# A change to a kernel

A Trainium2 kernel in raw Bass for eight cores. Each change is traced through the code before it is run; then its result is given, and at the end why.

## The inputs

From the reference program:

~~~python
kernel_name = 'mk_prb_d1_jaxref_2048_5848e3'
def setup_inputs(seed: int = 0):
    np.random.seed(seed)
    _w = jnp.asarray
    def _L0_attn_setup():
        import jax, jax.numpy as jnp
        import numpy as np
        HIDDEN = 2048
        NUM_HEADS = 16
        HEAD_DIM = HIDDEN // NUM_HEADS
        SCALE = HEAD_DIM ** (-0.5)
        key = jax.random.key(seed)
        ks = jax.random.split(key, 5)
        B, S = (2, 2048)
        init = HIDDEN ** (-0.5)
        return {'hidden_states': jax.random.normal(ks[0], (B, S, HIDDEN), dtype=jnp.float32), 'Wq': jax.random.normal(ks[1], (HIDDEN, HIDDEN), dtype=jnp.float32) * init, 'Wk': jax.random.normal(ks[2], (HIDDEN, HIDDEN), dtype=jnp.float32) * init, 'Wv': jax.random.normal(ks[3], (HIDDEN, HIDDEN), dtype=jnp.float32) * init, 'Wo': jax.random.normal(ks[4], (HIDDEN, HIDDEN), dtype=jnp.float32) * init}
    _L0_attn_in = _L0_attn_setup()
    def _L0_ffn_setup():
        import jax, jax.numpy as jnp
        import numpy as np
        B_, S, D = (4, 4096, 2048)
        OUT = 2048
        E, R = (8, 16)
        ALPHA = 32.0
        SCALING = ALPHA / R
        key = jax.random.key(seed)
        ks = jax.random.split(key, 6)
        x = jax.random.normal(ks[0], (B_, S, D), dtype=jnp.float32)
        W_base = jax.random.normal(ks[1], (OUT, D), dtype=jnp.float32) * D ** (-0.5)
        b_base = jax.random.normal(ks[2], (OUT,), dtype=jnp.float32) * 0.01
        router_W = jax.random.normal(ks[3], (E, D), dtype=jnp.float32) * D ** (-0.5)
        A = jax.random.normal(ks[4], (E, R, D), dtype=jnp.float32) * D ** (-0.5)
        Bw = jax.random.normal(ks[5], (E, OUT, R), dtype=jnp.float32) * 0.02
        return {'x': x, 'W_base': W_base, 'b_base': b_base, 'router_W': router_W, 'A': A, 'Bw': Bw}
    _L0_ffn_in = _L0_ffn_setup()
    _d = {
        "L0_attn_hidden_states": _L0_attn_in["hidden_states"],
        "L0_attn_Wq": _L0_attn_in["Wq"],
        "L0_attn_Wk": _L0_attn_in["Wk"],
        "L0_attn_Wv": _L0_attn_in["Wv"],
        "L0_attn_Wo": _L0_attn_in["Wo"],
        "L0_ffn_W_base": _L0_ffn_in["W_base"],
        "L0_ffn_b_base": _L0_ffn_in["b_base"],
        "L0_ffn_router_W": _L0_ffn_in["router_W"],
        "L0_ffn_A": _L0_ffn_in["A"],
        "L0_ffn_Bw": _L0_ffn_in["Bw"],
    }
    _x0 = _d["L0_attn_hidden_states"]
    _d["L0_attn_hidden_states"] = jax.random.normal(jax.random.fold_in(jax.random.key(seed), 1), (4, 2048, 2048), dtype=_x0.dtype)
    del _x0
    return _d
~~~

## The kernel

This version passes the check below. Parts that the changes do not touch are left out, as marked.

~~~python
import numpy as np
import ml_dtypes
import concourse.bass as bass
import concourse.mybir as mybir
from contextlib import ExitStack
from concourse.bass_utils import run_bass_kernel_spmd
F32 = mybir.dt.float32
BF16 = mybir.dt.bfloat16
AF = mybir.ActivationFunctionType
ALU = mybir.AluOpType
AX = mybir.AxisListType
D = 2048
S = 2048
SO = 1024
H = 16
E = 8
R = 16
NC_ = 16
TW = 256
NX = S // TW
XT = NC_ * TW
NT = S // 128
ER = E * R
AW = ER + E
WC = NC_ * 128
SCALE = 128.0 ** -0.5
SHIFT = -24.0
EPS = 1e-5
LAG = 3
NP = 5
PRO = (("V", 0), ("V", 1), ("V", 2), ("V", 3), ("K", 0), ("Q", 0), ("V", 4), ("V", 5), ("V", 6), ("V", 7), ("K", 1),
       ("Q", 1), ("V", 8), ("V", 9), ("V", 10), ("V", 11), ("K", 2), ("V", 12), ("V", 13), ("V", 14), ("K", 3),
       ("V", 15))
def pro_evicted(m):
    n = sum(kind == "V" for kind, _ in PRO[:m + 1])
    return n, m + 1 - n
def slot_units(h):
    if h < 15:
        units = [("K", s, 16) for s in range(4)] + [("Q", s, 16) for s in range(2)]
        if h < 12:
            units += [("V", 4 * (h % 4) + i, 16) for i in range(4)]
        return units
    return [("A", t, 4) for t in range(8)] + [("B", 0, 16), ("T", 0, 2), ("B", 1, 16)]
def ticks_after(h, t):
    total = sum(u[2] for u in slot_units(h))
    steps = 15 if 12 <= h < 15 else 16
    return min(total, -(-total * (t + 1) // steps))
def units_ending(h, t):
    out, at = [], 0
    before = ticks_after(h, t - 1) if t > 0 else 0
    for i, u in enumerate(slot_units(h)):
        at += u[2]
        if before < at <= ticks_after(h, t):
            out.append(i)
    return out
UNITS_BEFORE = [sum(10 if k < 12 else 6 for k in range(h)) for h in range(16)]
def turn(h, t):
    return 16 * h + t + max(h - 1, 0) + (1 if h >= 1 and t >= 2 else 0)
def sum_turn(h):
    return 16 * (h + 1) + 2 + h if h < 15 else turn(15, 15) + 1
def build():
    nc = bass.Bass("TRN2", target_bir_lowering=False)
    x_d = nc.dram_tensor("x", [NX, 128, NC_, TW], F32, kind="ExternalInput").ap()
    wq_d = nc.dram_tensor("wq", [H, 128, WC], F32, kind="ExternalInput").ap()
    wk_d = nc.dram_tensor("wk", [H, 128, WC], F32, kind="ExternalInput").ap()
    wv_d = nc.dram_tensor("wv", [4, 4, 128, WC], F32, kind="ExternalInput").ap()
    wo_d = nc.dram_tensor("wo", [NC_, 128, WC], F32, kind="ExternalInput").ap()
    wb_d = nc.dram_tensor("wb", [NC_, 128, WC], F32, kind="ExternalInput").ap()
    aw_d = nc.dram_tensor("aw", [128, NC_ * AW], F32, kind="ExternalInput").ap()
    bw_d = nc.dram_tensor("bw", [ER, D], F32, kind="ExternalInput").ap()
    bb_d = nc.dram_tensor("bb", [128, NC_], F32, kind="ExternalInput").ap()
    eye_d = nc.dram_tensor("eye", [128, 128], BF16, kind="ExternalInput").ap()
    y_d = nc.dram_tensor("y", [D, SO], F32, kind="ExternalOutput").ap()
    with ExitStack() as top:
        EC = top.enter_context
        def sb(name, shape, dt):
            return EC(nc.sbuf_tensor(name, shape, dt))
        xn_s = sb("xn_s", [128, NX * XT], BF16)
        attn_s = sb("attn_s", [128, H * SO], BF16)
        v_s = sb("v_s", [128, 2 * NT * 512], BF16)
        w_s = sb("w_s", [128, 8 * WC], BF16)
        k_s = sb("k_s", [128, 2 * S], BF16)
        q_s = sb("q_s", [128, 2 * SO], BF16)
        p_s = sb("p_s", [128, NP * SO], BF16)
        sum_s = sb("sum_s", [128, 2 * SO], BF16)
        rec_s = sb("rec_s", [128, SO], F32)
        aw_s = sb("aw_s", [128, NC_ * AW], BF16)
        bw_s = sb("bw_s", [ER, D], BF16)
        hm_s = sb("hm_s", [128, SO], BF16)
        ht_s = sb("ht_s", [128, SO], BF16)
        eye_s = sb("eye_s", [128, 128], BF16)
        mean_s = sb("mean_s", [128, 128], BF16)
        ones_s = sb("ones_s", [128, 128], BF16)
        comb_s = sb("comb_s", [128, 128], F32)
        r_s = sb("r_s", [128, NT], F32)
        warm_s = sb("warm_s", [128, 1], F32)
        bb_s = sb("bb_s", [128, NC_], F32)
        mx_s = sb("mx_s", [128, 8], F32)
        mk_s = sb("mk_s", [128, 8 * E], F32)
        c_s = sb("c_s", [128, 3], F32)
        sq_s = attn_s[:, 0:2 * XT]
        scr = attn_s[:, 2 * XT:2 * XT + 16 * TW]
        mp_s = scr[:, 0:2 * TW].bitcast(F32)
        sp_s = scr[:, 2 * TW:4 * TW].bitcast(F32)
        ln_s = scr[:, 4 * TW:6 * TW].bitcast(F32)
        mb_s = scr[:, 6 * TW:8 * TW]
        rb_s = scr[:, 8 * TW:16 * TW]
        stg_s = v_s[:, 0:NT * 512].bitcast(F32)
        P0 = EC(nc.psum_tensor("P0", [128, 1024], F32))
        P1 = EC(nc.psum_tensor("P1", [128, 1024], F32))
        PAV = EC(nc.psum_tensor("PAV", [128, 1024], F32))
        PPJ = EC(nc.psum_tensor("PPJ", [128, 1024], F32))
        PS = (P0, P1)
        def bank(b):
            return (P0, P1, PAV, PPJ)[b // 2][:, (b % 2) * 512:(b % 2 + 1) * 512]
        def sem(name):
            return EC(nc.semaphore(name))
        d_x = [sem(f"d_x{i}") for i in range(2 * NX)]
        d_wv = [sem(f"d_wv{i}") for i in range(4)]
        d_wk = [sem(f"d_wk{i}") for i in range(2)]
        d_wq = [sem(f"d_wq{i}") for i in range(2)]
        d_wo = [sem(f"d_wo{i}") for i in range(8)]
        d_xr = [sem(f"d_xr{i}") for i in range(4)]
        d_y = [sem(f"d_y{i}") for i in range(4)]
        d_aw, d_bw, d_bb, d_eye = (sem(n) for n in ("d_aw", "d_bw", "d_bb", "d_eye"))
        s_const, s_mp, s_mean, s_cen, s_sp, s_r, s_kq, s_xn, s_ev, s_rt, s_coll, s_norm, s_y = (
            sem(n) for n in ("s_const", "s_mp", "s_mean", "s_cen", "s_sp", "s_r", "s_kq", "s_xn", "s_ev", "s_rt",
                             "s_coll", "s_norm", "s_y"))
        a_warm, a_sq, a_ln, a_rstd, a_ev, a_turn, a_rec = (
            sem(n) for n in ("a_warm", "a_sq", "a_ln", "a_rstd", "a_ev", "a_turn", "a_rec"))
        t_m1, t_m2, t_s1, t_s2, t_r, t_pro, t_unit, t_sc, t_av, t_sum, t_base, t_y = (
            sem(n) for n in ("t_m1", "t_m2", "t_s1", "t_s2", "t_r", "t_pro", "t_unit", "t_sc", "t_av", "t_sum",
                             "t_base", "t_y"))
        xn4 = xn_s[:].rearrange("p (t c k) -> p t c k", c=NC_, k=TW)
        def xslice(c, s):
            return xn4[:, 2 * s:2 * s + 2, c, :]
        def xtok(c, t):
            o = (t // 2) * XT + c * TW + (t % 2) * 128
            return xn_s[:, o:o + 128]
        def two(ap):
            return ap.rearrange("p (a b) -> p a b", b=TW)
        def wslot(i):
            return w_s[:, i * WC:(i + 1) * WC]
        def wk(h, c):
            return wslot(4 + 2 * (h % 2))[:, c * 128:(c + 1) * 128]
        def wq(h, c):
            return wslot(5 + 2 * (h % 2))[:, c * 128:(c + 1) * 128]
        def wv(c):
            return w_s[:, c * 512:(c + 1) * 512]
        def kbuf(h):
            return k_s[:, (h % 2) * S:(h % 2 + 1) * S]
        def qbuf(h):
            return q_s[:, (h % 2) * SO:(h % 2 + 1) * SO]
        def vbuf(g, t):
            o = ((g % 2) * NT + t) * 512
            return v_s[:, o:o + 512]
        def pbuf(i):
            return p_s[:, (i % NP) * SO:(i % NP + 1) * SO]
        def sumbuf(h):
            return sum_s[:, (h % 2) * SO:(h % 2 + 1) * SO]
        def ybank(u):
            return bank(((7, 6), (0, 1), (2, 3), (4, 5))[u // 2 % 4][u % 2])
        def xres(u):
            return stg_s[:, (u % 4) * 512:(u % 4 + 1) * 512]
        def yout(u):
            return stg_s[:, (4 + u % 4) * 512:(5 + u % 4) * 512]
        block = EC(nc.Block())
        @block.sync
        def _(e):
            e.dma_start(out=eye_s[:], in_=eye_d).then_inc(d_eye, 16)
            e.dma_start(out=bb_s[:], in_=bb_d).then_inc(d_bb, 16)
            for u in range(32):
                j, s = u // 2, u % 2
                if u == 0:
                    e.wait_ge(t_av, 16 * 12)
                if u >= 4:
                    e.wait_ge(s_y, u - 3)
                e.dma_start(out=two(xres(u)), in_=x_d[2 * s:2 * s + 2, :, j, :].rearrange("t p k -> p t k")
                            ).then_inc(d_xr[u % 4], 16)
        @block.gpsimd
        def _(e):
            def load_x(i):
                for half in range(2):
                    o = i * XT + half * (XT // 2)
                    e.dma_start(out=xn_s[:, o:o + XT // 2].rearrange("p (c k) -> p c k", k=TW),
                                in_=x_d[i, :, half * 8:half * 8 + 8, :]).then_inc(d_x[2 * i + half], 16)
            def load_wv(g):
                for part in range(4):
                    e.dma_start(out=wslot(part), in_=wv_d[g, part]).then_inc(d_wv[part], 16)
            def load_wkq(h):
                e.dma_start(out=wslot(4 + 2 * (h % 2)), in_=wk_d[h]).then_inc(d_wk[h % 2], 16)
                e.dma_start(out=wslot(5 + 2 * (h % 2)), in_=wq_d[h]).then_inc(d_wq[h % 2], 16)
            def load_wo(n):
                src = (wb_d, wo_d)[n % 2][n // 2]
                e.dma_start(out=wslot(n % 8), in_=src).then_inc(d_wo[n % 8], 16)
            load_x(0)
            load_x(1)
            load_wv(0)
            load_wkq(0)
            for i in range(2, NX):
                load_x(i)
            load_wkq(1)
            e.dma_start(out=bw_s[:], in_=bw_d).then_inc(d_bw, 16)
            e.dma_start(out=aw_s[:], in_=aw_d).then_inc(d_aw, 16)
            e.wait_ge(t_pro, len(PRO))
            load_wv(1)
            for h in range(2, H):
                if h >= 3:
# ... lines 209 to 228 left out
        def _(e):
            e.memset(mean_s[:], 1.0 / D)
            e.memset(ones_s[:], 1.0)
            e.memset(comb_s[:], 1.0 / 32)
            e.memset(c_s[:, 0:1], SHIFT)
            e.memset(c_s[:, 1:2], EPS)
            e.memset(c_s[:, 2:3], 0.0).then_inc(s_const, 1)
            def xchunks(i, half):
                o = i * XT + half * (XT // 2)
                return xn_s[:, o:o + XT // 2].rearrange("p (c k) -> p c k", k=TW)
            def rows(buf, i):
                return buf[:, i * TW:(i + 1) * TW].unsqueeze(1).to_broadcast([128, NC_ // 2, TW])
            def mean_parts(i):
                e.wait_ge(t_m1, i + 1)
                if i >= 1:
                    e.wait_ge(t_m2, i)
                e.tensor_copy(mp_s, bank(0)[:, 0:TW]).then_inc(s_mp, 1)
            def centre(i):
                e.wait_ge(t_m2, i + 1)
                if i >= 2:
                    e.wait_ge(s_cen, 2 * i - 2)
                e.tensor_copy(mb_s[:, (i % 2) * TW:(i % 2 + 1) * TW], bank(1)[:, 0:TW]).then_inc(s_mean, 1)
                e.wait_ge(s_mean, i + 1)
                for half in range(2):
                    e.tensor_sub(xchunks(i, half), xchunks(i, half), rows(mb_s, i % 2)).then_inc(s_cen, 1)
            def square_parts(i):
                e.wait_ge(t_s1, i + 1)
                if i >= 1:
                    e.wait_ge(t_s2, i)
                e.tensor_copy(sp_s, bank(2)[:, 0:TW]).then_inc(s_sp, 1)
            def by_token(i):
                e.wait_ge(t_r, i + 1)
                e.tensor_copy(r_s[:, 2 * i:2 * i + 2], bank(3)[:, TW:TW + 2]).then_inc(s_r, 1)
            def evict_kq(kind, s):
                m = PRO.index((kind, s))
                e.wait_ge(t_pro, m + 1)
                e.wait_ge(a_rstd, 2 * s + 2)
                dst = kbuf(0) if kind == "K" else qbuf(0)
                e.tensor_mul(dst[:, s * 512:(s + 1) * 512], bank(4 + m % 4), rb_s[:, s * 512:(s + 1) * 512]
                             ).then_inc(s_kq, 1)
            def scale(i):
                e.wait_ge(t_pro, (6, 6, 12, 12, 17, 17, 22, 22)[i])
                e.wait_ge(a_rstd, i + 1)
                e.wait_ge(a_sq, 2 * i + 2)
                e.wait_ge(s_cen, 2 * i + 2)
                for half in range(2):
                    e.tensor_mul(xchunks(i, half), xchunks(i, half), rows(rb_s, i)).then_inc(s_xn, 1)
            mean_parts(0)
            centre(0)
            mean_parts(1)
            centre(1)
            square_parts(0)
            square_parts(1)
            by_token(0)
            by_token(1)
            mean_parts(2)
            evict_kq("K", 0)
            centre(2)
            evict_kq("Q", 0)
            mean_parts(3)
            square_parts(2)
            centre(3)
            scale(0)
            by_token(2)
            mean_parts(4)
            scale(1)
            square_parts(3)
            centre(4)
            mean_parts(5)
            by_token(3)
            evict_kq("K", 1)
            centre(5)
            square_parts(4)
            mean_parts(6)
            evict_kq("Q", 1)
            centre(6)
            scale(2)
            by_token(4)
            scale(3)
            square_parts(5)
            mean_parts(7)
            centre(7)
            by_token(5)
            square_parts(6)
            square_parts(7)
            evict_kq("K", 2)
            by_token(6)
            scale(4)
            scale(5)
            by_token(7)
            evict_kq("K", 3)
            scale(6)
            scale(7)
            def collapse(g):
                h, t = g // 16, g % 16
                e.wait_ge(a_turn, turn(h, t) + 1)
                if t == 0:
                    if h >= 2:
                        e.wait_ge(t_sum, h - 1)
                    e.tensor_copy(sumbuf(h), pbuf(g)).then_inc(s_coll, 1)
                else:
                    e.wait_ge(s_coll, g)
                    e.tensor_add(sumbuf(h), sumbuf(h), pbuf(g)).then_inc(s_coll, 1)
            def normalise(h):
                e.wait_ge(a_rec, h + 1)
                e.wait_ge(t_av, 16 * (h + 1))
                e.tensor_mul(attn_s[:, h * SO:(h + 1) * SO], PAV[:], rec_s[:]).then_inc(s_norm, 1)
            def evict(h, i):
                kind, idx, _ = slot_units(h)[i]
# ... lines 338 to 375 left out
            for u in range(31):
# ... lines 377 to 381 left out
                e.scalar_tensor_tensor(yout(u), ybank(u), bb_s[:, j:j + 1], xres(u),
                                       ALU.add, ALU.add).then_inc(s_y, 1)
            for half in range(2):
                part = slice(half * TW, (half + 1) * TW)
                e.wait_ge(t_y, 32 + half)
                if half == 0:
                    e.wait_ge(d_xr[3], 16 * 8)
                    e.wait_ge(d_y[3], 16 * 7)
                e.scalar_tensor_tensor(yout(31)[:, part], ybank(31 + half)[:, 0:TW], bb_s[:, 15:16],
                                       xres(31)[:, part], ALU.add, ALU.add).then_inc(s_y, 1)
        @block.scalar
        def _(e):
            e.wait_ge(s_const, 1)
            e.activation(warm_s[:], c_s[:, 2:3], AF.Exp, bias=c_s[:, 2:3]).then_inc(a_warm, 1)
            def square(i):
                for half in range(2):
                    e.wait_ge(s_cen, 2 * i + half + 1)
                    if i >= 2:
                        e.wait_ge(t_s1, i - 1)
                    o, q = i * XT + half * (XT // 2), (i % 2) * XT + half * (XT // 2)
                    e.activation(sq_s[:, q:q + XT // 2], xn_s[:, o:o + XT // 2], AF.Square,
                                 bias=c_s[:, 2:3]).then_inc(a_sq, 1)
            def rstd(i):
                e.wait_ge(t_s2, i + 1)
                if i >= 1:
                    e.wait_ge(a_rstd, i)
                e.activation(ln_s, bank(3)[:, 0:TW], AF.Ln, bias=c_s[:, 1:2]).then_inc(a_ln, 1)
                e.wait_ge(a_ln, i + 1)
                e.activation(rb_s[:, i * TW:(i + 1) * TW], ln_s, AF.Exp, bias=c_s[:, 2:3],
                             scale=-0.5).then_inc(a_rstd, 1)
            def evict_v(*tiles):
                for t in tiles:
                    m = PRO.index(("V", t))
                    e.wait_ge(t_pro, m + 1)
                    e.wait_ge(s_r, t // 2 + 1)
                    e.activation(vbuf(0, t), bank(4 + m % 4), AF.Copy, scale=r_s[:, t:t + 1]).then_inc(a_ev, 1)
            square(0)
            square(1)
            rstd(0)
            rstd(1)
            evict_v(0, 1, 2, 3)
            square(2)
            rstd(2)
            square(3)
            evict_v(4, 5)
            rstd(3)
            square(4)
            evict_v(6, 7)
            rstd(4)
            square(5)
            evict_v(8)
            square(6)
            rstd(5)
            evict_v(9, 10)
            square(7)
            rstd(6)
            evict_v(11)
            rstd(7)
            evict_v(12, 13, 14, 15)
            def recip(h):
                e.wait_ge(t_sum, h + 1)
                if h >= 1:
                    e.wait_ge(s_norm, h)
                e.activation(rec_s[:], PS[sum_turn(h) % 2][:], AF.Ln, bias=c_s[:, 2:3]).then_inc(a_turn, 1)
                e.wait_ge(a_turn, sum_turn(h) + 1)
                e.activation(rec_s[:], rec_s[:], AF.Exp, bias=c_s[:, 2:3], scale=-1.0).then_inc(a_rec, 1)
            for h in range(H):
                for t in range(16):
                    g = 16 * h + t
                    e.wait_ge(t_sc, g + 1)
                    if g >= NP:
                        e.wait_ge(t_av, g - NP + 1)
                        e.wait_ge(s_coll, g - NP + 1)
                    e.activation(pbuf(g), PS[turn(h, t) % 2][:], AF.Exp, bias=c_s[:, 0:1],
                                 scale=SCALE).then_inc(a_turn, 1)
                    if h >= 1 and t == 1:
                        recip(h - 1)
            recip(15)
            for u in range(31):
                j, s = u // 2, u % 2
                e.wait_ge(s_y, u + 1)
                e.dma_start(out=y_d[j * 128:(j + 1) * 128, s * 512:(s + 1) * 512], in_=yout(u)
                            ).then_inc(d_y[u % 4], 16)
            for half in range(2):
                o = SO - 2 * TW + half * TW
                e.wait_ge(s_y, 32 + half)
                e.dma_start(out=y_d[15 * 128:16 * 128, o:o + TW], in_=yout(31)[:, half * TW:(half + 1) * TW]
                            ).then_inc(d_y[3], 16)
            for i in range(4):
                e.wait_ge(d_y[i], 16 * (9 if i == 3 else 8))
        @block.tensor
        def _(e):
            e.wait_ge(s_const, 1)
            def quarter(out, c):
                return out[32 * (c % 4):32 * (c % 4) + 32, 0:TW]
            def mean_parts(i):
                if i >= 1:
                    e.wait_ge(s_mp, i)
                for c in range(NC_):
                    if c % 8 == 0:
                        e.wait_ge(d_x[2 * i + c // 8], 16)
                    last = e.matmul(quarter(bank(0), c), lhsT=mean_s[:, 0:32], rhs=xn4[:, i, c, :],
                                    start=(c < 4), stop=(c >= NC_ - 4), tile_position=(0, 32 * (c % 4)))
                last.then_inc(t_m1, 1)
            def mean(i):
                e.wait_ge(s_mp, i + 1)
                if i >= 1:
                    e.wait_ge(s_mean, i)
                e.matmul(bank(1)[:, 0:TW], lhsT=comb_s[:], rhs=mp_s, start=True, stop=True).then_inc(t_m2, 1)
            def square_parts(i):
                if i >= 1:
                    e.wait_ge(s_sp, i)
                for c in range(NC_):
                    if c % 8 == 0:
                        e.wait_ge(a_sq, 2 * i + c // 8 + 1)
                    o = (i % 2) * XT + c * TW
                    last = e.matmul(quarter(bank(2), c), lhsT=mean_s[:, 0:32], rhs=sq_s[:, o:o + TW],
                                    start=(c < 4), stop=(c >= NC_ - 4), tile_position=(0, 32 * (c % 4)))
                last.then_inc(t_s1, 1)
            def variance(i):
                e.wait_ge(s_sp, i + 1)
                if i >= 1:
                    e.wait_ge(a_ln, i)
                    e.wait_ge(s_r, i)
                e.matmul(bank(3)[:, 0:TW], lhsT=comb_s[:], rhs=sp_s, start=True, stop=True).then_inc(t_s2, 1)
            def by_token(i):
                e.wait_ge(a_rstd, i + 1)
                for k in range(2):
                    o = i * TW + k * 128
                    last = e.matmul(bank(3)[:, TW + k:TW + k + 1], lhsT=rb_s[0:1, o:o + 128], rhs=ones_s[0:1, 0:1],
                                    start=True, stop=True)
                last.then_inc(t_r, 1)
            def pro_bank(m):
                if m >= 4:
                    v, kq = pro_evicted(m - 4)
                    if PRO[m - 4][0] == "V":
                        e.wait_ge(a_ev, v)
                    else:
                        e.wait_ge(s_kq, kq)
                return bank(4 + m % 4)
            def pro_v(t):
                out = pro_bank(PRO.index(("V", t)))
                for c in range(NC_):
                    if c % 8 == 0:
                        e.wait_ge(s_cen, 2 * (t // 2) + c // 8 + 1)
                    last = e.matmul(out, lhsT=xtok(c, t), rhs=wv(c), start=(c == 0), stop=(c == NC_ - 1))
                    if c == NC_ - 1:
                        last.then_inc(t_pro, 1)
                    if c == 7:
                        yield
            def pro_kq(kind, s):
                out = pro_bank(PRO.index((kind, s)))
                e.wait_ge(s_cen, 4 * s + 4)
                w = wk if kind == "K" else wq
                for c in range(NC_):
                    last = e.matmul(two(out), lhsT=w(0, c), rhs=xslice(c, s), start=(c == 0), stop=(c == NC_ - 1))
                    if c == NC_ - 1:
                        last.then_inc(t_pro, 1)
                    if c == 7:
                        yield
            def both(unit):
                for _ in unit:
                    pass
# ... lines 545 to 571 left out
            e.wait_ge(d_wq[0], 16)
            unit = pro_kq("Q", 0)
            next(unit)
            mean(2)
            both(unit)
            unit = pro_v(4)
            next(unit)
            mean_parts(3)
            both(unit)
            square_parts(2)
            mean(3)
            unit = pro_v(5)
            next(unit)
            variance(2)
            both(unit)
            unit = pro_v(6)
            next(unit)
            by_token(2)
            mean_parts(4)
            both(unit)
            unit = pro_v(7)
            next(unit)
            square_parts(3)
            mean(4)
            both(unit)
            variance(3)
            mean_parts(5)
            both(pro_kq("K", 1))
            by_token(3)
            mean(5)
            unit = pro_kq("Q", 1)
            next(unit)
            square_parts(4)
            mean_parts(6)
            both(unit)
            variance(4)
            mean(6)
            both(pro_v(8))
            by_token(4)
            unit = pro_v(9)
            next(unit)
            square_parts(5)
            mean_parts(7)
            both(unit)
            variance(5)
            mean(7)
            both(pro_v(10))
            by_token(5)
            square_parts(6)
            unit = pro_v(11)
            next(unit)
            variance(6)
            both(unit)
            unit = pro_kq("K", 2)
            next(unit)
            square_parts(7)
            both(unit)
            unit = pro_v(12)
            next(unit)
            by_token(6)
            both(unit)
            variance(7)
            both(pro_v(13))
            by_token(7)
            both(pro_v(14))
            both(pro_kq("K", 3))
            both(pro_v(15))
            def base(j, s, out):
                n = 2 * j
                e.wait_ge(d_wo[n % 8], 16 * (n // 8 + 1))
                for c in range(NC_):
                    last = e.matmul(two(out), lhsT=wslot(n % 8)[:, c * 128:(c + 1) * 128], rhs=xslice(c, s),
                                    start=(c == 0), stop=False)
                    if c == NC_ - 1 and s == 1:
                        last.then_inc(t_base, 1)
                    yield
            def fill(h):
                for i, (kind, idx, _) in enumerate(slot_units(h)):
                    n = UNITS_BEFORE[h] + (8 if kind == "T" else i)
                    if kind == "B":
                        e.wait_ge(s_ev, UNITS_BEFORE[15] + 8 + idx)
                        yield from base(0, idx, ybank(idx))
                        continue
                    out = bank(6 + n % 2)
                    if n < 2:
                        e.wait_ge(a_ev, pro_evicted(len(PRO) - 4 + n)[0])
                    else:
                        e.wait_ge(s_ev, n - 1)
# ... lines 660 to 698 left out
                    if kind == "T":
                        e.wait_ge(d_eye, 16)
                        e.wait_ge(s_ev, UNITS_BEFORE[15] + 8)
                        for t in range(8):
                            last = e.transpose(out.bitcast(BF16)[:, t * 128:(t + 1) * 128],
                                               hm_s[:, t * 128:(t + 1) * 128], eye_s[:])
                            if t == 7:
                                last.then_inc(t_unit, 1)
                            if t % 4 == 3:
                                yield
            def scores(h, t):
                if t == 0:
                    if h == 0:
                        e.wait_ge(s_kq, 6)
                        e.wait_ge(s_mean, NX)
                    else:
                        e.wait_ge(s_ev, UNITS_BEFORE[h - 1] + 6)
                if turn(h, t) == 1:
                    e.wait_ge(s_r, NX)
                if turn(h, t) >= 2:
                    e.wait_ge(a_turn, turn(h, t) - 1)
                for s in range(2):
                    last = e.matmul(PS[turn(h, t) % 2][:, s * 512:(s + 1) * 512],
                                    lhsT=kbuf(h)[:, t * 128:(t + 1) * 128], rhs=qbuf(h)[:, s * 512:(s + 1) * 512],
                                    start=True, stop=True)
                last.then_inc(t_sc, 1)
            def weighted(g):
                h, t = g // 16, g % 16
                e.wait_ge(a_turn, turn(h, t) + 1)
                if t == 0:
                    if h == 0:
                        e.wait_ge(a_ev, NT)
                    else:
                        e.wait_ge(s_norm, h)
                        if h % 4 == 0:
# ... lines 734 to 739 left out
            def row_sums(h):
                e.wait_ge(s_coll, 16 * (h + 1))
                e.wait_ge(a_turn, sum_turn(h) - 1)
                for s in range(2):
                    last = e.matmul(PS[sum_turn(h) % 2][:, s * 512:(s + 1) * 512], lhsT=ones_s[:],
                                    rhs=sumbuf(h)[:, s * 512:(s + 1) * 512], start=True, stop=True)
                last.then_inc(t_sum, 1)
# ... lines 747 to 791 left out
            for half in range(2):
                e.wait_ge(s_y, 24 + half)
                out = ybank(31 + half)[:, 0:TW]
                o = SO - 2 * TW + half * TW
# ... lines 796 to 804 left out
def _heads(w):
    w = np.asarray(w, np.float32).reshape(NC_, 128, NC_, 128)
    return np.ascontiguousarray(w.transpose(0, 3, 2, 1)).reshape(NC_, 128, WC)
def kernel(L0_attn_hidden_states, L0_attn_Wq, L0_attn_Wk, L0_attn_Wv,
# ... lines 809 to 811 left out
    B = x.shape[0]
    wv = np.asarray(L0_attn_Wv, np.float32).reshape(4, 512, 4, 4, 128)
    aw = np.concatenate([np.asarray(L0_ffn_A, np.float32).reshape(ER, D),
                         np.asarray(L0_ffn_router_W, np.float32)], axis=0)
    shared = {
        "wq": _heads(L0_attn_Wq),
        "wk": _heads(L0_attn_Wk),
        "wv": np.ascontiguousarray(wv.transpose(0, 2, 4, 3, 1)).reshape(4, 4, 128, WC),
        "wo": _heads(L0_attn_Wo),
        "wb": _heads(L0_ffn_W_base),
        "aw": np.ascontiguousarray(aw.reshape(AW, NC_, 128).transpose(2, 1, 0)).reshape(128, NC_ * AW),
        "bw": np.ascontiguousarray(np.asarray(L0_ffn_Bw, np.float32).transpose(0, 2, 1).reshape(ER, D)),
        "bb": np.ascontiguousarray(np.asarray(L0_ffn_b_base, np.float32).reshape(NC_, 128).T),
        "eye": np.eye(128, dtype=ml_dtypes.bfloat16),
    }
    in_maps = []
    for core in range(2 * B):
        b, g = divmod(core, 2)
        seq = np.roll(x[b], -g * SO, axis=0)
        m = dict(shared)
        m["x"] = np.ascontiguousarray(seq.reshape(NX, TW, NC_, 128).transpose(0, 3, 2, 1))
        in_maps.append(m)
    nc = build()
    res = run_bass_kernel_spmd(nc, in_maps, core_ids=list(range(2 * B)))
    out = np.empty((B, S, D), dtype=np.float32)
    for core in range(2 * B):
        b, g = divmod(core, 2)
# ... lines 839 to 841 left out
~~~

## The check

Each version is built for the chip and then run in the instruction-level simulator with its race detector on. The run must end, and the outputs must be finite and agree with the reference within bounds. A version can fail by a data race, a semaphore race, a deadlock, NaN or inf, wrong values, a read of memory that it has not written, or a refusal by the build. The simulator fills memory that was never written with NaN and refuses most reads of bytes that still belong to an earlier tile.

## Change 1, to the kernel above

~~~diff
--- before.py
+++ after.py
@@ -28,6 +28,8 @@
 EPS = 1e-5
 LAG = 3
 NP = 5
+BY_ROW = (4, 5, 6)
+BY_SUM = (0, 1, 2, 3, 7)
 PRO = (("V", 0), ("V", 1), ("V", 2), ("V", 3), ("K", 0), ("Q", 0), ("V", 4), ("V", 5), ("V", 6), ("V", 7), ("K", 1),
        ("Q", 1), ("V", 8), ("V", 9), ("V", 10), ("V", 11), ("K", 2), ("V", 12), ("V", 13), ("V", 14), ("K", 3),
        ("V", 15))
@@ -70,6 +72,7 @@
     bw_d = nc.dram_tensor("bw", [ER, D], F32, kind="ExternalInput").ap()
     bb_d = nc.dram_tensor("bb", [128, NC_], F32, kind="ExternalInput").ap()
     eye_d = nc.dram_tensor("eye", [128, 128], BF16, kind="ExternalInput").ap()
+    xt_d = nc.dram_tensor("xt", [len(BY_ROW), 128, 2, D], F32, kind="ExternalInput").ap()
     y_d = nc.dram_tensor("y", [D, SO], F32, kind="ExternalOutput").ap()
     with ExitStack() as top:
         EC = top.enter_context
@@ -94,6 +97,11 @@
         comb_s = sb("comb_s", [128, 128], F32)
         r_s = sb("r_s", [128, NT], F32)
         warm_s = sb("warm_s", [128, 1], F32)
+        bn_s = sb("bn_s", [128, 2 * 4 * 6], F32)
+        mv_s = sb("mv_s", [128, 2 * 2 * len(BY_ROW)], F32)
+        lt_s = sb("lt_s", [128, 2], F32)
+        dm_s = sb("dm_s", [128, TW], BF16)
+        dr_s = sb("dr_s", [128, TW], BF16)
         bb_s = sb("bb_s", [128, NC_], F32)
         mx_s = sb("mx_s", [128, 8], F32)
         mk_s = sb("mk_s", [128, 8 * E], F32)
@@ -105,6 +113,7 @@
         ln_s = scr[:, 4 * TW:6 * TW].bitcast(F32)
         mb_s = scr[:, 6 * TW:8 * TW]
         rb_s = scr[:, 8 * TW:16 * TW]
+        xt_s = (attn_s[:, 12 * 1024:16 * 1024], attn_s[:, 0:XT])
         stg_s = v_s[:, 0:NT * 512].bitcast(F32)
         P0 = EC(nc.psum_tensor("P0", [128, 1024], F32))
         P1 = EC(nc.psum_tensor("P1", [128, 1024], F32))
@@ -116,6 +125,7 @@
         def sem(name):
             return EC(nc.semaphore(name))
         d_x = [sem(f"d_x{i}") for i in range(2 * NX)]
+        d_xt = [sem(f"d_xt{i}") for i in range(len(BY_ROW))]
         d_wv = [sem(f"d_wv{i}") for i in range(4)]
         d_wk = [sem(f"d_wk{i}") for i in range(2)]
         d_wq = [sem(f"d_wq{i}") for i in range(2)]
@@ -123,6 +133,7 @@
         d_xr = [sem(f"d_xr{i}") for i in range(4)]
         d_y = [sem(f"d_y{i}") for i in range(4)]
         d_aw, d_bw, d_bb, d_eye = (sem(n) for n in ("d_aw", "d_bw", "d_bb", "d_eye"))
+        s_bn, s_mv, s_dm, s_dr, a_lt, a_rt = (sem(n) for n in ("s_bn", "s_mv", "s_dm", "s_dr", "a_lt", "a_rt"))
         s_const, s_mp, s_mean, s_cen, s_sp, s_r, s_kq, s_xn, s_ev, s_rt, s_coll, s_norm, s_y = (
             sem(n) for n in ("s_const", "s_mp", "s_mean", "s_cen", "s_sp", "s_r", "s_kq", "s_xn", "s_ev", "s_rt",
                              "s_coll", "s_norm", "s_y"))
@@ -197,8 +208,16 @@
             load_x(1)
             load_wv(0)
             load_wkq(0)
-            for i in range(2, NX):
+            load_x(2)
+            load_x(3)
+            for k, i in enumerate(BY_ROW):
+                if k == 1:
+                    e.wait_ge(t_s1, 3)
+                if k == 2:
+                    e.wait_ge(s_mv, 2)
+                e.dma_start(out=xt_s[k % 2].rearrange("p (t w) -> p t w", w=D), in_=xt_d[k]).then_inc(d_xt[k], 16)
                 load_x(i)
+            load_x(7)
             load_wkq(1)
             e.dma_start(out=bw_s[:], in_=bw_d).then_inc(d_bw, 16)
             e.dma_start(out=aw_s[:], in_=aw_d).then_inc(d_aw, 16)
@@ -239,7 +258,7 @@
             def rows(buf, i):
                 return buf[:, i * TW:(i + 1) * TW].unsqueeze(1).to_broadcast([128, NC_ // 2, TW])
             def mean_parts(i):
-                e.wait_ge(t_m1, i + 1)
+                e.wait_ge(t_m1, BY_SUM.index(i) + 1)
                 if i >= 1:
                     e.wait_ge(t_m2, i)
                 e.tensor_copy(mp_s, bank(0)[:, 0:TW]).then_inc(s_mp, 1)
@@ -252,13 +271,39 @@
                 for half in range(2):
                     e.tensor_sub(xchunks(i, half), xchunks(i, half), rows(mb_s, i % 2)).then_inc(s_cen, 1)
             def square_parts(i):
-                e.wait_ge(t_s1, i + 1)
+                e.wait_ge(t_s1, BY_SUM.index(i) + 1)
                 if i >= 1:
                     e.wait_ge(t_s2, i)
                 e.tensor_copy(sp_s, bank(2)[:, 0:TW]).then_inc(s_sp, 1)
             def by_token(i):
-                e.wait_ge(t_r, i + 1)
+                e.wait_ge(t_r, BY_SUM.index(i) + 1)
                 e.tensor_copy(r_s[:, 2 * i:2 * i + 2], bank(3)[:, TW:TW + 2]).then_inc(s_r, 1)
+            def row_moments(i, k):
+                n = BY_ROW.index(i)
+                if k == 0:
+                    e.wait_ge(d_xt[n], 16)
+                if n >= 1:
+                    e.wait_ge(s_mv, 2 * n)
+                for j in range(4):
+                    e.bn_stats(out=bn_s[:, (4 * k + j) * 6:(4 * k + j + 1) * 6],
+                               in_=xt_s[n % 2][:, k * D + j * 512:k * D + (j + 1) * 512]).then_inc(s_bn, 1)
+                e.wait_ge(s_bn, 8 * n + 4 * k + 4)
+                o = 2 * (2 * n + k)
+                e.bn_aggr(out=mv_s[:, o:o + 2], in_=bn_s[:, 24 * k:24 * k + 24]).then_inc(s_mv, 1)
+            def diagonals(i):
+                n = BY_ROW.index(i)
+                e.wait_ge(d_eye, 16)
+                e.wait_ge(s_mv, 2 * n + 2)
+                if n >= 1:
+                    e.wait_ge(t_s2, i)
+                for k in range(2):
+                    o = 2 * (2 * n + k)
+                    e.tensor_scalar(dm_s[:, k * 128:(k + 1) * 128], eye_s[:], mv_s[:, o:o + 1], 1.0,
+                                    ALU.mult, ALU.mult).then_inc(s_dm, 1)
+                e.wait_ge(a_rt, n + 1)
+                for k in range(2):
+                    e.tensor_scalar(dr_s[:, k * 128:(k + 1) * 128], eye_s[:], r_s[:, 2 * i + k:2 * i + k + 1], 1.0,
+                                    ALU.mult, ALU.mult).then_inc(s_dr, 1)
             def evict_kq(kind, s):
                 m = PRO.index((kind, s))
                 e.wait_ge(t_pro, m + 1)
@@ -269,7 +314,8 @@
             def scale(i):
                 e.wait_ge(t_pro, (6, 6, 12, 12, 17, 17, 22, 22)[i])
                 e.wait_ge(a_rstd, i + 1)
-                e.wait_ge(a_sq, 2 * i + 2)
+                if i in BY_SUM:
+                    e.wait_ge(a_sq, 2 * BY_SUM.index(i) + 2)
                 e.wait_ge(s_cen, 2 * i + 2)
                 for half in range(2):
                     e.tensor_mul(xchunks(i, half), xchunks(i, half), rows(rb_s, i)).then_inc(s_xn, 1)
@@ -288,35 +334,35 @@
             mean_parts(3)
             square_parts(2)
             centre(3)
-            scale(0)
+            row_moments(4, 0)
             by_token(2)
-            mean_parts(4)
-            scale(1)
+            row_moments(4, 1)
             square_parts(3)
+            diagonals(4)
             centre(4)
-            mean_parts(5)
             by_token(3)
             evict_kq("K", 1)
+            row_moments(5, 0)
+            evict_kq("Q", 1)
+            row_moments(5, 1)
+            diagonals(5)
             centre(5)
-            square_parts(4)
-            mean_parts(6)
-            evict_kq("Q", 1)
+            scale(0)
+            row_moments(6, 0)
+            row_moments(6, 1)
+            diagonals(6)
             centre(6)
-            scale(2)
-            by_token(4)
-            scale(3)
-            square_parts(5)
+            evict_kq("K", 2)
+            scale(1)
             mean_parts(7)
             centre(7)
-            by_token(5)
-            square_parts(6)
+            scale(2)
+            scale(3)
             square_parts(7)
-            evict_kq("K", 2)
-            by_token(6)
             scale(4)
-            scale(5)
             by_token(7)
             evict_kq("K", 3)
+            scale(5)
             scale(6)
             scale(7)
             def collapse(g):
@@ -397,7 +443,7 @@
                 for half in range(2):
                     e.wait_ge(s_cen, 2 * i + half + 1)
                     if i >= 2:
-                        e.wait_ge(t_s1, i - 1)
+                        e.wait_ge(t_s1, 4 if i == 7 else i - 1)
                     o, q = i * XT + half * (XT // 2), (i % 2) * XT + half * (XT // 2)
                     e.activation(sq_s[:, q:q + XT // 2], xn_s[:, o:o + XT // 2], AF.Square,
                                  bias=c_s[:, 2:3]).then_inc(a_sq, 1)
@@ -406,14 +452,29 @@
                 if i >= 1:
                     e.wait_ge(a_rstd, i)
                 e.activation(ln_s, bank(3)[:, 0:TW], AF.Ln, bias=c_s[:, 1:2]).then_inc(a_ln, 1)
-                e.wait_ge(a_ln, i + 1)
+                e.wait_ge(a_ln, BY_SUM.index(i) + 1)
                 e.activation(rb_s[:, i * TW:(i + 1) * TW], ln_s, AF.Exp, bias=c_s[:, 2:3],
                              scale=-0.5).then_inc(a_rstd, 1)
+            def row_rstd(i):
+                n = BY_ROW.index(i)
+                e.wait_ge(s_mv, 2 * n + 2)
+                if n >= 1:
+                    e.wait_ge(a_rt, n)
+                e.activation(lt_s[:], mv_s[:, 4 * n:4 * n + 4].rearrange("p (k v) -> p k v", v=2)[:, :, 1], AF.Ln,
+                             bias=c_s[:, 1:2]).then_inc(a_lt, 1)
+                e.wait_ge(a_lt, n + 1)
+                e.activation(r_s[:, 2 * i:2 * i + 2], lt_s[:], AF.Exp, bias=c_s[:, 2:3], scale=-0.5).then_inc(a_rt, 1)
+            def spread_rstd(i):
+                e.wait_ge(t_s2, i + 1)
+                e.activation(rb_s[:, i * TW:(i + 1) * TW], bank(3)[:, 0:TW], AF.Copy).then_inc(a_rstd, 1)
             def evict_v(*tiles):
                 for t in tiles:
                     m = PRO.index(("V", t))
                     e.wait_ge(t_pro, m + 1)
-                    e.wait_ge(s_r, t // 2 + 1)
+                    if t // 2 in BY_SUM:
+                        e.wait_ge(s_r, BY_SUM.index(t // 2) + 1)
+                    else:
+                        e.wait_ge(a_rt, BY_ROW.index(t // 2) + 1)
                     e.activation(vbuf(0, t), bank(4 + m % 4), AF.Copy, scale=r_s[:, t:t + 1]).then_inc(a_ev, 1)
             square(0)
             square(1)
@@ -424,20 +485,22 @@
             rstd(2)
             square(3)
             evict_v(4, 5)
+            row_rstd(4)
             rstd(3)
-            square(4)
+            spread_rstd(4)
             evict_v(6, 7)
-            rstd(4)
-            square(5)
+            row_rstd(5)
             evict_v(8)
-            square(6)
-            rstd(5)
+            spread_rstd(5)
             evict_v(9, 10)
+            row_rstd(6)
+            evict_v(11)
+            spread_rstd(6)
+            evict_v(12)
             square(7)
-            rstd(6)
-            evict_v(11)
+            evict_v(13)
             rstd(7)
-            evict_v(12, 13, 14, 15)
+            evict_v(14, 15)
             def recip(h):
                 e.wait_ge(t_sum, h + 1)
                 if h >= 1:
@@ -476,7 +539,7 @@
                 return out[32 * (c % 4):32 * (c % 4) + 32, 0:TW]
             def mean_parts(i):
                 if i >= 1:
-                    e.wait_ge(s_mp, i)
+                    e.wait_ge(s_mp, BY_SUM.index(i))
                 for c in range(NC_):
                     if c % 8 == 0:
                         e.wait_ge(d_x[2 * i + c // 8], 16)
@@ -484,25 +547,28 @@
                                     start=(c < 4), stop=(c >= NC_ - 4), tile_position=(0, 32 * (c % 4)))
                 last.then_inc(t_m1, 1)
             def mean(i):
-                e.wait_ge(s_mp, i + 1)
+                e.wait_ge(s_mp, BY_SUM.index(i) + 1)
                 if i >= 1:
                     e.wait_ge(s_mean, i)
                 e.matmul(bank(1)[:, 0:TW], lhsT=comb_s[:], rhs=mp_s, start=True, stop=True).then_inc(t_m2, 1)
             def square_parts(i):
+                n = BY_SUM.index(i)
                 if i >= 1:
-                    e.wait_ge(s_sp, i)
+                    e.wait_ge(s_sp, n)
                 for c in range(NC_):
                     if c % 8 == 0:
-                        e.wait_ge(a_sq, 2 * i + c // 8 + 1)
+                        e.wait_ge(a_sq, 2 * n + c // 8 + 1)
                     o = (i % 2) * XT + c * TW
                     last = e.matmul(quarter(bank(2), c), lhsT=mean_s[:, 0:32], rhs=sq_s[:, o:o + TW],
                                     start=(c < 4), stop=(c >= NC_ - 4), tile_position=(0, 32 * (c % 4)))
                 last.then_inc(t_s1, 1)
             def variance(i):
-                e.wait_ge(s_sp, i + 1)
-                if i >= 1:
+                e.wait_ge(s_sp, BY_SUM.index(i) + 1)
+                if 1 <= i < 4:
                     e.wait_ge(a_ln, i)
                     e.wait_ge(s_r, i)
+                if i == 7:
+                    e.wait_ge(a_rstd, 7)
                 e.matmul(bank(3)[:, 0:TW], lhsT=comb_s[:], rhs=sp_s, start=True, stop=True).then_inc(t_s2, 1)
             def by_token(i):
                 e.wait_ge(a_rstd, i + 1)
@@ -511,6 +577,18 @@
                     last = e.matmul(bank(3)[:, TW + k:TW + k + 1], lhsT=rb_s[0:1, o:o + 128], rhs=ones_s[0:1, 0:1],
                                     start=True, stop=True)
                 last.then_inc(t_r, 1)
+            def spread(i):
+                n = BY_ROW.index(i)
+                e.wait_ge(s_mean, i)
+                e.wait_ge(s_dm, 2 * n + 2)
+                e.matmul(bank(1)[:, 0:TW], lhsT=ones_s[:], rhs=dm_s[:], start=True, stop=True).then_inc(t_m2, 1)
+                if n == 0:
+                    e.wait_ge(a_ln, 4)
+                    e.wait_ge(s_r, 3)
+                else:
+                    e.wait_ge(a_rstd, i)
+                e.wait_ge(s_dr, 2 * n + 2)
+                e.matmul(bank(3)[:, 0:TW], lhsT=ones_s[:], rhs=dr_s[:], start=True, stop=True).then_inc(t_s2, 1)
             def pro_bank(m):
                 if m >= 4:
                     v, kq = pro_evicted(m - 4)
@@ -587,55 +665,45 @@
             unit = pro_v(6)
             next(unit)
             by_token(2)
-            mean_parts(4)
             both(unit)
             unit = pro_v(7)
             next(unit)
             square_parts(3)
-            mean(4)
             both(unit)
             variance(3)
-            mean_parts(5)
-            both(pro_kq("K", 1))
+            unit = pro_kq("K", 1)
+            next(unit)
+            spread(4)
+            both(unit)
             by_token(3)
-            mean(5)
-            unit = pro_kq("Q", 1)
-            next(unit)
-            square_parts(4)
-            mean_parts(6)
-            both(unit)
-            variance(4)
-            mean(6)
+            both(pro_kq("Q", 1))
             both(pro_v(8))
-            by_token(4)
             unit = pro_v(9)
             next(unit)
-            square_parts(5)
+            spread(5)
+            both(unit)
+            both(pro_v(10))
+            both(pro_v(11))
+            unit = pro_kq("K", 2)
+            next(unit)
+            spread(6)
+            both(unit)
+            both(pro_v(12))
             mean_parts(7)
-            both(unit)
-            variance(5)
+            unit = pro_v(13)
+            next(unit)
             mean(7)
-            both(pro_v(10))
-            by_token(5)
-            square_parts(6)
-            unit = pro_v(11)
-            next(unit)
-            variance(6)
-            both(unit)
-            unit = pro_kq("K", 2)
+            both(unit)
+            both(pro_v(14))
+            unit = pro_kq("K", 3)
             next(unit)
             square_parts(7)
             both(unit)
-            unit = pro_v(12)
-            next(unit)
-            by_token(6)
-            both(unit)
             variance(7)
-            both(pro_v(13))
+            unit = pro_v(15)
+            next(unit)
             by_token(7)
-            both(pro_v(14))
-            both(pro_kq("K", 3))
-            both(pro_v(15))
+            both(unit)
             def base(j, s, out):
                 n = 2 * j
                 e.wait_ge(d_wo[n % 8], 16 * (n // 8 + 1))
@@ -714,7 +782,7 @@
                     else:
                         e.wait_ge(s_ev, UNITS_BEFORE[h - 1] + 6)
                 if turn(h, t) == 1:
-                    e.wait_ge(s_r, NX)
+                    e.wait_ge(s_r, len(BY_SUM))
                 if turn(h, t) >= 2:
                     e.wait_ge(a_turn, turn(h, t) - 1)
                 for s in range(2):
@@ -829,6 +897,8 @@
         b, g = divmod(core, 2)
         seq = np.roll(x[b], -g * SO, axis=0)
         m = dict(shared)
+        m["xt"] = np.ascontiguousarray(np.stack([seq[i * TW:(i + 1) * TW].reshape(2, 128, D).transpose(1, 0, 2)
+                                                 for i in BY_ROW]))
         m["x"] = np.ascontiguousarray(seq.reshape(NX, TW, NC_, 128).transpose(0, 3, 2, 1))
         in_maps.append(m)
     nc = build()
~~~

### Trace

1. The diff in order.
 - Constants `BY_ROW` (4, 5, 6) and `BY_SUM` (0, 1, 2, 3, 7).
 - New DRAM input `xt`; new tiles `bn_s`, `mv_s`, `lt_s`, `dm_s`, `dr_s`; `xt_s` as two views of `attn_s`.
 - New semaphores `d_xt` (3), `s_bn`, `s_mv`, `s_dm`, `s_dr`, `a_lt`, `a_rt`.
 - GpSimd: `xt` loads are interleaved with `load_x(4..6)`.
 - Vector: semaphore counts reindexed through `BY_SUM`; new `row_moments` and `diagonals`; a new prologue order; `centre` itself is unedited.
 - Scalar: new `row_rstd` and `spread_rstd`, a new order, and `square(7)` waits `t_s1` 4.
 - Tensor: `spread` replaces `mean_parts`, `mean`, `square_parts`, `variance` and `by_token` for tiles 4 to 6, in a new order; the `s_r` wait in `scores` becomes `len(BY_SUM)`.
 - Host: `xt` is built as token-major rows.

2. Space. The old tiles per partition: `xn_s` 65536; `attn_s`, `v_s`, `w_s` 3 x 32768; `k_s` 8192; `q_s` 4096; `p_s` 10240; `sum_s` 4096; `rec_s` 4096; `aw_s` 4352; `bw_s` 4096; `hm_s` and `ht_s` 4096; `eye_s`, `mean_s`, `ones_s` 768; `comb_s` 512; the small ones 64 + 4 + 64 + 32 + 256 + 12 = 432. The total is 208816. The new tiles add 192 + 48 + 8 + 512 + 512 = 1272, giving 210088 against about 208 KiB. It fits with about 2,700 bytes over. Semaphores go from about 76 to 85.

3. The `xt_s` aliases. `attn_s` has 16384 columns: `sq_s` takes 0:8192, `scr` 8192:12288, `xt_s[0]` 12288:16384 and `xt_s[1]` 0:4096, which is square slot 0. Does the tile 5 load overwrite squares still in use? Slot 0 serves tiles 0 and 2, and `e.wait_ge(t_s1, 3)` holds the load until `square_parts(2)` has read them. Tile 7 squares go to slot 1. The tile 6 load reuses `xt_s[0]` after `s_mv` 2, which follows both `bn_aggr` of tile 4, each of which waited on `s_bn`. The aliases are ordered.

4. The new Vector operands. `bn_stats` reads 512 bf16 elements and writes 6 fp32 ones; four groups make 24 columns, and `bn_aggr` gives mean and variance in `mv_s[:, o:o + 2]`. Offsets for n=0 are 0 and 2, for n=2 they are 8 and 10, inside 12 columns. `s_bn` thresholds are 4 and 8 for tile 4, and 20 and 24 for tile 6, matching four increments per call. `dm_s` is `eye_s` times a per-partition mean, and ones-transposed times that diagonal puts token t's mean on every partition of column t. The arithmetic is right.

5. Removed blocks and the waits that went with them. For i = 4, 5, 6 the Tensor queue no longer runs `mean_parts(i)`, whose body held `e.wait_ge(d_x[2 * i + c // 8], 16)`. Those were the waits on `d_x[8]` to `d_x[13]`. Every earlier reader of `xn_s` tile i was ordered behind them: `mean_parts` raised `t_m1`, then came `s_mp`, `mean`, `t_m2`, then `centre`. Which line now takes that role?

6. Candidates for tile 4. `load_x(4)` writes `xn_s` columns 16384:20480 and raises `d_x[8]` and `d_x[9]`. The first reader is `centre(4)`: it waits `t_m2` 5, `s_cen` 6 and `s_mean` 5, then runs `tensor_sub(xchunks(4, half), ...)`, reading and writing those bytes.
 - `t_m2` 5 comes from the first matmul of `spread(4)`, which waits `s_mean` 4, `s_dm` 2 and reads only `ones_s` and `dm_s`.
 - `s_dm` comes from `diagonals(4)`, which waits `d_eye`, `s_mv` and then `a_rt`.
 - `s_mv` comes from `row_moments(4, k)`, which waits `d_xt[0]` 16, the completion of the other load.
 No wait on `d_x[8]` or `d_x[9]` lies in this chain.

7. Could `d_xt[0]` stand for it? The order on GpSimd is the `xt` DMA first, then `load_x(4)`, so the awaited DMA is the earlier one. The Trainium skill's DMA page says that two DMAs are not ordered by sharing a queue, and that only the full completion count of a DMA shows that its data has landed. Nothing then orders the `load_x(4)` writes before `centre(4)`.

8. Could another wait cover it? GpSimd's `wait_ge(t_s1, 3)` and `wait_ge(s_mv, 2)` concern other transfers. Of the Tensor queue's printed code only `mean_parts` waits on `d_x`, and it now runs for tiles in `BY_SUM`; `mean_parts(7)` waits `d_x[14]` and `d_x[15]`, separate semaphores and too late. `pro_v(8)` onward waits `s_cen`, itself downstream of `centre(4)`. Lines 545 to 571 are left out; they precede the `Q` 0 unit and no diff line adds a wait there. Tiles 5 and 6 have the same gap: `d_xt[1]` and `d_xt[2]` are awaited, `d_x[10]` to `d_x[13]` are not.

9. Bank 3. `by_token(3)` on Tensor now follows `spread(4)`. It waits `a_rstd` 4, while `spread_rstd(4)` on Scalar reads `bank(3)[:, 0:TW]` after `t_s2` 5 and raises `a_rstd` to 5. Can the write to columns 256 and 257 overlap that read? The matmul waits only for `rstd(3)`, and the second half of `K` 1 between them is delay rather than order. The PSUM page makes bank and quadrant the unit of conflict, so this is a second unordered pair, a bank conflict.

10. Deadlock. DVE `diagonals(4)` waits `a_rt` 1; Scalar's `row_rstd(4)` follows `evict_v(4, 5)`, which needs `s_r` 3 from `by_token(2)`, earlier on DVE. `spread(4)` needs `a_ln` 4 from `rstd(3)`, whose `variance(3)` needs `s_sp` 4 from `square_parts(3)`, placed before `diagonals(4)`. `K` 1 waits `s_cen` 8, met after `centre(3)`. The GpSimd waits at `t_s1` 3 and `s_mv` 2 need only tiles up to 3 and `xt` 4, already issued. No cycle appears.

11. Later counts. `rstd(7)` waits `a_rstd` 7 and `a_ln` 5, and five `a_ln` increments exist. `variance(7)` waits `a_rstd` 7. `square(7)` waits `t_s1` 4, which covers slot 1's last use by tile 3. `by_token(7)` needs `t_r` 5, consistent with five calls. These agree.

12. Weighing. The missing completion waits on `d_x[8]` to `d_x[13]` exist on every schedule, since no chain joins those DMA writes to the `tensor_sub` that reads and rewrites the bytes. The data may well have arrived by then in simulated time, so NaN is less likely than a report from the race detector. The bank 3 overlap is a second fault of the same class. The forecast is a data race, met first at `centre(4)` against `load_x(4)`.

Verdict before the run: it fails with a data race (chance of passing: 4 in 100).

### Result

The version failed with a data race.

~~~text
PsumBankConflict: PSUM bank conflict (core 0): Activation READ(P1) and the earlier PE WRITE(P1) both use PSUM bank 3, partitions 0-31, and nothing orders them: the earlier instruction is PE instruction #322 and engine Activation is only synchronized with PE instructions through #312.
Prior Instruction I-3556 :  PE Matmult out=[dt.float32@P1_set+769:[[1024, 128], [1, 1]]] in=[dt.bfloat16@ones_s_set:[[128, 1], [1, 1]], dt.bfloat16@attn_s_set+11136:[[16384, 1], [1, 128]]] start_tensor_calc=True stop_tensor_calc=True tile_size=(32, 128) tile_position=(0, 0)  update:S[t_r]++1
Current Instruction I-1933 : ACT Activation out=[dt.bfloat16@attn_s_set+11264:[[16384, 128], [1, 256]]] in=[dt.float32@P1_set+512:[[1024, 128], [1, 256]], 0, 1, 0] func=ActivationFunctionType.Copy  update:S[a_rstd]++1
~~~

## Trying a fix

Step 9 found this pair: matmul #322 at `P1_set+769` is `by_token(3)` with k=1, and Activation, ordered only through PE #312, is `spread_rstd(4)`. The repair needs `a_rstd` 5 there; steps 6 to 8 need the `d_x` waits restored for `BY_ROW` tiles.

~~~diff
--- before.py
+++ after.py
@@ -270,4 +270,6 @@
                 e.wait_ge(s_mean, i + 1)
                 for half in range(2):
+                    if i in BY_ROW:
+                        e.wait_ge(d_x[2 * i + half], 16)
                     e.tensor_sub(xchunks(i, half), xchunks(i, half), rows(mb_s, i % 2)).then_inc(s_cen, 1)
             def square_parts(i):
@@ -572,5 +574,5 @@
                 e.matmul(bank(3)[:, 0:TW], lhsT=comb_s[:], rhs=sp_s, start=True, stop=True).then_inc(t_s2, 1)
             def by_token(i):
-                e.wait_ge(a_rstd, i + 1)
+                e.wait_ge(a_rstd, 5 if i == 3 else i + 1)
                 for k in range(2):
                     o = i * TW + k * 128
~~~

`a_rstd` 5 puts `by_token(3)` after the bank 3 read, and Scalar reaches it without needing `s_r` 4, so no cycle forms. Each `tensor_sub` of tiles 4 to 6 now follows its own load, whose GpSimd waits need only earlier work. Later bank 3 writers already wait for `a_rstd` and `s_dr`. The remaining risk is a fault so far hidden, such as an alias or the build of a new operand; a pass is likely. Chance of passing: 86 in 100.

The patched version passed the check.

The run confirms that the two hunks together pass the check, though not on a chip; neither hunk was run alone. Waiting for `a_rstd` 5 cures the bank 3 fault with the order it lacked. It gives up the overlap of `by_token(3)`, and of the Tensor work queued behind it, with `spread_rstd(4)`. Placing `by_token(3)` before `spread(4)` is another place to mend, but `e.wait_ge(s_r, 3)` in `spread` would then have to wait for 4, so that Vector's copy out of bank 3 is done before the bank is written again. The statement that later bank 3 writers wait for `a_rstd` and `s_dr` holds only for `spread(5)` and `spread(6)`: `variance(7)` waits for `s_sp` and `a_rstd`, and `by_token(7)` for `a_rstd` alone. The need for the `d_x` waits rests on the code.

## Why change 1 failed

The deciding rule, that two engines must not touch one bank and quadrant at once even at other columns, is in the message and in the Trainium skill's PSUM page. In the passing kernel `by_token(3)` preceded `variance(4)`, whose `t_s2` released `rstd(4)`, the next Scalar reader of the bank.

The `d_x` gap has its own rule: a reader must be ordered after the completion of the load it reads, as by a wait for the load's full completion count, its own or that of another engine it is ordered behind. In the passing kernel `mean_parts` waited for that count for every tile, ahead of `centre`.

The PSUM page gives `PSUM_COLLISION` and wrong data for a colliding reader, with less of it wrong for smaller footprints. If the two accesses overlap on a chip, the run can end with that error and some of tile 4's scales can be wrong (not run).

The trace in hindsight. The forecast of a data race was right, but its leading cause, the missing `d_x` waits, is not the pair reported. Step 9 named the reported pair, with its columns, bank and semaphores, and step 12 then ranked it second.

Step 12 is false in "met first at `centre(4)` against `load_x(4)`": the report is of bank 3.

The `d_x[8]` to `d_x[13]` gap of steps 5 to 8 follows from the printed code, but no run shows it; the patched version closes it with `e.wait_ge(d_x[2 * i + half], 16)` before each `tensor_sub`. The total 210088 and the 85 semaphores recount correctly.

To carry over. When a reordering places a new writer and reader of a PSUM bank ahead of an older write to other columns of that bank, check that the older write and the new reader are ordered, one way or the other, by bank and quadrant rather than by column.
